# A change to a kernel

A Trainium2 kernel in raw Bass. Each change is traced through the code before it is run; then its result is given, and at the end why.

## The inputs

From the reference program:

~~~python
kernel_name = 'mk_decoder_postln_d1_seqx_r4_e75f2b'
~~~

The reference program's inputs, by name, type and shape:

~~~text
x: float32 [8, 256, 256]
ctx_1024: float32 [8, 256, 256]
L0_attn_in_proj_w: float32 [2, 1024, 256]
L0_attn_conv_w: float32 [2, 512, 4]
L0_attn_conv_b: float32 [2, 512]
L0_attn_x_proj_w: float32 [2, 144, 512]
L0_attn_dt_proj_w: float32 [2, 512, 16]
L0_attn_dt_proj_b: float32 [2, 512]
L0_attn_A_log: float32 [2, 512, 64]
L0_attn_D_skip: float32 [2, 512]
L0_attn_out_proj_w: float32 [2, 256, 512]
L0_xattn_Wk: float32 [256, 256]
L0_xattn_Wv: float32 [256, 256]
L0_xattn_bv: float32 [256]
L0_xattn_Wq: float32 [256, 256]
L0_xattn_bq: float32 [256]
L0_xattn_Wo: float32 [256, 256]
L0_xattn_bo: float32 [256]
L0_ffn_gate_w: float32 [8, 256]
L0_ffn_w1: float32 [8, 1024, 256]
L0_ffn_b1: float32 [8, 1024]
L0_ffn_w2: float32 [8, 256, 1024]
L0_ffn_b2: float32 [8, 256]
~~~

## The kernel

This version passes the check below. Parts that the changes do not touch are left out, as marked.

~~~python
from collections import namedtuple
from contextlib import ExitStack
import numpy as np
from concourse import mybir
F32 = mybir.dt.float32
BF16 = mybir.dt.bfloat16
ALU = mybir.AluOpType
ACT = mybir.ActivationFunctionType
AX_X = mybir.AxisListType.X
P = 128
ROWS, L, D = 8, 256, 256
LAYERS, DI, S, R, TAPS = 2, 512, 64, 16, 4
E, HID = 8, 1024
KD = D // P
KI = DI // P
KL = L // P
KH = HID // P
PAIRS = KH // 2
BANK = 512
HALF = S // 2
EPS = 1e-5
CG = 4
NA, NH, NHC = 3, 3, 3
AHEAD = 2
LAG = 2
NW = 3
DT0 = S
ONE = DT0 + R
JOBS = [(0, 0)]
for _b in range(1, ROWS):
    JOBS += [(0, _b), (1, _b - 1)]
JOBS.append((1, ROWS - 1))
NJ = len(JOBS)
STEPS = NJ * S
JOB_OF = {job: n for n, job in enumerate(JOBS)}
def is_turned(i):
    return i % S % 3 == 2 and i > 12
TURNED = [i for i in range(STEPS) if is_turned(i)]
TURNED_TO = [sum(t < i for t in TURNED) for i in range(STEPS + 1)]
PLAIN_TO = [i - TURNED_TO[i] for i in range(STEPS + 1)]
Task = namedtuple("Task", "piece eng ns needs opens frees")
MM, TURN, EVICT, HALF_EVICT = 440, 125, 620, 470
WINDOW, PE_OVER, FIRST = 24, 0, 1500
def task(name, n, part, eng, ns, *needs, opens=None, frees=None):
    return Task((name, n, part), eng, ns, needs, opens, frees)
def tasks_pre(n):
    l, b = JOBS[n]
    src = () if l == 0 else (("next_copy", JOB_OF[0, b], 0),)
    before = ()
    if n >= 2:
        before = (("next", n - 2, 1),) if JOBS[n - 2][0] == 0 else (("proj", JOBS[n - 2][1], 1),)
    out = []
    for tc in range(KL):
        out += [task("z", n, tc, "PE", 4 * MM, *src, opens="G"),
                task("z_copy", n, tc, "ACT", EVICT, ("z", n, tc), frees=("z", n, tc))]
    for half in range(2):
        out.append(task("u", n, half, "PE", 4 * MM, *src, *before, opens="G"))
        for j in range(TAPS):
            needs = [("u", n, half)]
            if j > 0 or half > 0:
                needs.append(("tap", n, (half, j - 1) if j else (half - 1, TAPS - 1)))
            if half > 0 and j > 1:
                needs.append(("add_tap", n, (0, j - 1)))
            out.append(task("tap", n, (half, j), "ACT", 2 * HALF_EVICT, *needs, frees=("u", n, half) if j == TAPS - 1 else None))
            if j > 0:
                out.append(task("add_tap", n, (half, j), "POOL", 1200, ("tap", n, (half, j))))
    out += [task("silu", n, 0, "ACT", 4800, ("z_copy", n, 1), ("add_tap", n, (1, TAPS - 1))),
            task("c", n, 0, "PE", 4 * MM, ("silu", n, 0), opens="G"),
            task("c_copy", n, 0, "ACT", 400, ("c", n, 0), frees=("c", n, 0)),
            task("b", n, 0, "PE", 4 * MM, ("silu", n, 0), opens="G"),
            task("b", n, 1, "PE", 4 * MM, ("b", n, 0)),
            task("b_hi", n, 0, "ACT", 2 * EVICT, ("b", n, 1)),
            task("b_rest", n, 0, "DVE", 680, ("b_hi", n, 0), frees=("b", n, 0)),
            task("b_mid", n, 0, "ACT", EVICT, ("b_rest", n, 0)),
            task("b_rest2", n, 0, "POOL", 1200, ("b_mid", n, 0)),
            task("b_lo", n, 0, "ACT", 2 * EVICT, ("b_rest2", n, 0))]
    for half in range(2):
        chain = (("log", n, 0),) if half else ()
        out += [task("dt", n, half, "PE", 2 * MM, ("c_copy", n, 0), opens="G"),
                task("soft", n, half, "ACT", 2 * EVICT, ("dt", n, half), *chain),
                task("log", n, half, "ACT", EVICT, ("soft", n, half)),
                task("dt_end", n, half, "DVE", 680, ("log", n, half), frees=("dt", n, half)),
                task("dtu", n, half, "POOL", 1300, ("dt_end", n, half), *((("dtu", n, 0),) if half else ()))]
    return out + (tasks_turned(n) if n else [])
def tasks_turned(n):
    out = [task("b_turn", n, 0, "PE", 4 * TURN, ("b_hi", n, 0), opens="G"),
            task("bT_copy", n, 0, "ACT", 330, ("b_turn", n, 0), frees=("b_turn", n, 0))]
    for tc in range(KL):
        out += [task("dtu_turn", n, tc, "PE", KI * TURN, ("dtu", n, 1), opens="G"),
                task("dtu_copy", n, tc, "ACT", EVICT, ("dtu_turn", n, tc), frees=("dtu_turn", n, tc))]
    out.append(task("skip", n, 0, "ACT", 4 * HALF_EVICT, ("dtu", n, 1), ("c_copy", n, 0), ("b_hi", n, 0)))
    return out
def tasks_post(n):
    l, b = JOBS[n]
    out = []
    for half in range(2):
        out += [task("turn", n, half, "PE", 4 * TURN, ("gate", n), opens="G"),
                task("g_copy", n, half, "ACT", EVICT, ("turn", n, half), frees=("turn", n, half))]
    copied = ("g_copy", n, 0), ("g_copy", n, 1)
    if l == 0:
        out += [task("next", n, 0, "PE", 4 * MM, *copied, opens="G"),
                task("next", n, 1, "PE", 4 * MM, ("next", n, 0)),
                task("next_copy", n, 0, "ACT", EVICT, ("next", n, 1), frees=("next", n, 0))]
    else:
        out += [task("proj", b, 0, "PE", 4 * MM, *copied, opens="G"),
                task("proj", b, 1, "PE", 4 * MM, ("proj", b, 0)),
                task("resid1", b, 0, "DVE", 2000, ("proj", b, 1), frees=("proj", b, 0)),
                task("rstd", b, 0, "POOL", 700, ("resid1", b, 0)),
                task("norm1", b, 0, "DVE", 800, ("rstd", b, 0))]
    return out
def tasks_row(b):
    out, last = [], []
    def then(name, part, eng, ns, *needs, **bank):
        out.append(task(name, b, part, eng, ns, *needs, *last, **bank))
        last[:] = [(name, b, part)]
    if b > 0:
        last.append(("b2_add", b - 1, 0))
    for name in "kv":
        then(name, 0, "PE", 4 * MM, opens="G")
        then(f"{name}_copy", 0, "ACT", EVICT, frees=(name, b, 0))
    then("x1_turn", 0, "PE", 4 * TURN, ("norm1", b, 0), opens="G")
    then("x1_copy", 0, "ACT", EVICT, frees=("x1_turn", b, 0))
    then("q", 0, "PE", 4 * MM, opens="G")
    then("q_copy", 0, "ACT", 2 * HALF_EVICT, frees=("q", b, 0))
    then("score", 0, "PE", 4 * MM, opens="G")
    then("max", 0, "DVE", 900)
    then("prob", 0, "ACT", 1300, frees=("score", b, 0))
    then("prob_norm", 0, "DVE", 1000)
    then("p_turn", 0, "PE", 4 * TURN, opens="G")
    then("p_copy", 0, "ACT", EVICT, frees=("p_turn", b, 0))
    then("av", 0, "PE", 4 * MM, opens="G")
    then("av_copy", 0, "ACT", 2 * HALF_EVICT, frees=("av", b, 0))
    then("o", 0, "PE", 3 * MM, opens="G")
    then("o", 1, "PE", 3 * MM)
    then("resid2", 0, "DVE", 2000, frees=("o", b, 0))
    then("rstd", 1, "POOL", 700)
    then("norm2", 0, "DVE", 800, *((("add", b - 1, 0),) if b > 0 else ()))
    then("x2_turn", 0, "PE", 4 * TURN, opens="G")
    then("x2_copy", 0, "ACT", EVICT, *((("add", b - 2, E - 1),) if b > 1 else ()), frees=("x2_turn", b, 0))
    then("logit", 0, "PE", 900, opens="G")
    then("logit_max", 0, "DVE", 350, frees=("logit", b, 0))
# ... lines 142 to 145 left out
    then("weights", 0, "DVE", 900)
    then("w_turn", 0, "PE", 250, opens="G")
    then("w_copy", 0, "ACT", 370, frees=("w_turn", b, 0))
    then("b2", 0, "PE", 2 * MM, opens="G")
    then("b2_add", 0, "DVE", 700, frees=("b2", b, 0))
    return out
def tasks_experts(b):
    out, last = [], ()
    pairs = [(e, p) for e in range(E) for p in range(PAIRS)]
    for q, (e, p) in enumerate(pairs):
        for i in range(2):
            out.append(task("hid", b, (e, p, i), "PE", 2 * MM, ("b2_add", b, 0), *((("hid", b, (e, p, 0)),) if i else ()),
                            opens=None if i else "G"))
        used = (("out", b, (*pairs[q - 2], 1)),) if q >= 2 else ()
        out.append(task("relu", b, (e, p), "ACT", 2 * HALF_EVICT, ("hid", b, (e, p, 1)), *used, frees=("hid", b, (e, p, 0))))
        for i in range(2):
            out.append(task("out", b, (e, p, i), "PE", 2 * MM, ("relu", b, (e, p)), *last, opens="M" if p == i == 0 else None))
            last = (("out", b, (e, p, i)),)
        if p == PAIRS - 1:
            needs = (("add", b, e - 1),) if e else ()
            out.append(task("add", b, e, "DVE", 860, ("out", b, (e, p, 1)), *needs, frees=("out", b, (e, 0, 0))))
    out += [task("bn3", b, 0, "DVE", 1400, ("add", b, E - 1)),
            task("rstd", b, 2, "POOL", 700, ("bn3", b, 0)),
            task("norm3", b, 0, "DVE", 800, ("rstd", b, 2))]
    return out
class Schedule:
    SLACK = {"PE": 1500, "ACT": 3000, "DVE": 100, "POOL": 1500}
    def __init__(self):
        self.beside = {i: [] for i in range(-AHEAD, STEPS + LAG)}
        self.head, self.tail = [], []
        self.turn, self.filled, self.bank_at = {}, {}, {"G": 0.0, "M": 0.0}
        self.at = dict.fromkeys(("PE", "ACT", "DVE", "POOL"), 0.0)
        self.done, self.chains = {}, [tasks_pre(0), [], []]
        self.run_off(self.head, "GM", "M")
        self.chains[0] += tasks_turned(0)
        self.at = dict.fromkeys(self.at, max(self.at.values()))
        self.loop()
        self.bank_at.update(dict.fromkeys(("U0", "U1", "B0", "B1"), max(self.at.values())))
        self.run_off(self.tail, ("G", "U0", "U1"), ("M", "B0", "B1"))
        self.span = max(self.at.values())
    def best_bank(self, which):
        return min((k for k in which if self.bank_at[k] is not None), key=lambda k: self.bank_at[k], default=None)
    def start(self, t, banks):
        if any(x not in self.done for x in t.needs):
            return None, None
        at = max([self.at[t.eng]] + [self.done[x] + 60 for x in t.needs])
        if not t.opens:
            return at, None
        k = self.best_bank(banks[t.opens])
        return (None, None) if k is None else (max(at, self.bank_at[k] + 60), k)
    def place(self, chain, t, at, k, where):
        chain.remove(t)
        where.append(t.piece)
        self.at[t.eng] = self.done[t.piece] = at + t.ns
        if k:
            self.turn[t.piece] = k, self.filled.get(k, 0)
            self.filled[k] = self.filled.get(k, 0) + 1
            self.bank_at[k] = None
        if t.frees:
            self.bank_at[self.turn[t.frees][0]] = at + t.ns
    def run_off(self, where, small, sums):
        banks = {"G": small, "M": sums}
        while any(self.chains):
            ready = []
            for rank, chain in enumerate(self.chains):
                for t in chain[:WINDOW]:
                    at, k = self.start(t, banks)
                    if at is not None:
                        ready.append((at, rank, chain, t, k))
            at, _, chain, t, k = min(ready, key=lambda r: r[:2])
            self.place(chain, t, at, k, where)
    def fill(self, where, limit):
        banks = {"G": "G", "M": "M"}
        while True:
            ready = []
            for rank, chain in enumerate(self.chains):
                for t in chain[:WINDOW]:
                    at, k = self.start(t, banks)
                    if at is not None and at <= self.at[t.eng] + self.SLACK[t.eng] and at + t.ns <= limit[t.eng] + (FIRST if rank == 0 and t.eng == "ACT" else 0):
                        ready.append((at + 2000 * rank, rank, chain, t, at, k))
            if not ready:
                return
            _, _, chain, t, at, k = min(ready, key=lambda r: r[:2])
            self.place(chain, t, at, k, where)
    def loop(self):
        at = self.at
        fill_end, scan_end, decay_end, c_end, sum_end = ({} for _ in range(5))
        never = at["PE"]
        def fill_x(i):
            at["PE"] = fill_end[i] = max(at["PE"], scan_end.get(i - 2, never), scaled.get(i, 0)) + (1050 if is_turned(i) else 240)
        def decay(i):
            if i < STEPS:
                if is_turned(i):
                    before = TURNED[TURNED_TO[i] - 1] if TURNED_TO[i] else None
                    at["ACT"] = scaled[i] = max(at["ACT"], fill_end.get(before, never)) + 1270
                at["ACT"] = decay_end[i] = max(at["ACT"], scan_end.get(i - NA, never)) + 1700
        scaled = {}
        fill_x(0)
        for i in range(-AHEAD, 0):
            decay(i + AHEAD)
        for i in range(-1, STEPS + LAG):
            n, s = divmod(i, S)
            j = i - LAG
            if i >= 0:
                if j >= 0 and j % S == 0 and i + 1 < STEPS:
                    fill_x(i + 1)
                if j >= 0:
                    at["PE"] = sum_end[j] = max(at["PE"], c_end[j]) + 1050 * (2 if j % S == S - 1 else 1)
                if i + 1 < STEPS and (i + 1) not in fill_end:
                    fill_x(i + 1)
                decay(i + AHEAD)
                if j >= S and j % S == 0 or j == STEPS - 1:
                    g = j // S - (j < STEPS - 1)
                    at["DVE"] = self.done["gate", g] = max(at["DVE"], sum_end[g * S + S - 1]) + 1250
            if i + 1 < STEPS:
                begin = max(at["DVE"], fill_end[i + 1]) + (0 if is_turned(i + 1) else 1180)
                at["DVE"] = max(begin, decay_end[i + 1], c_end.get(i + 1 - NH, never)) + 1120
            if 0 <= i < STEPS:
                at["POOL"] = c_end[i] = max(at["POOL"], scan_end[i], sum_end.get(i - NHC, never)) + 2380
            if i >= 0:
                if s == LAG and n > 0:
                    self.chains[0] += tasks_post(n - 1)
                if s == LAG + 1 or i == 1:
                    if n + 1 < NJ and i != LAG + 1:
                        self.chains[0] += tasks_pre(n + 1)
                    if n > 0 and n <= NJ and JOBS[n - 1][0] == 1:
                        self.chains[1] += tasks_row(JOBS[n - 1][1])
                        self.chains[2] += tasks_experts(JOBS[n - 1][1])
                then = at["DVE"] + 1120
                room = then - 1050 - (1050 if is_turned(i + 2) else 240) + PE_OVER
                limit = {"PE": room if i + 1 < STEPS else 1e12, "ACT": then + 500, "POOL": then + 600,
                         "DVE": at["DVE"] + 2100 if i + 1 < STEPS and not is_turned(i + 1) else 0}
                self.fill(self.beside[i], limit)
            if i + 1 < STEPS:
# ... lines 280 to 285 left out
    def __init__(self, eng):
        self.eng, self.passed = eng, {}
    def wait_ge(self, sem, value):
        if value > self.passed.get(sem, 0):
            self.eng.wait_ge(sem, value)
            self.passed[sem] = value
class Own:
    def __init__(self, sem):
        self.sem, self.value = sem, 0
    def mark(self, made):
        made.then_inc(self.sem, 1)
        self.value += 1
def decoder_block(nc, io, out):
    plan = Schedule()
    turn = plan.turn
    with ExitStack() as ctx:
        def sb(name, shape, dt=F32):
            return ctx.enter_context(nc.sbuf_tensor(name, shape, dt))
        def psum(name, shape):
            return ctx.enter_context(nc.psum_tensor(name, shape, F32))
        def sem(name):
            return ctx.enter_context(nc.semaphore(name))
        psY = psum("psY", [P, KL, DI])
        psX = [psum(f"psX{i}", [P, KI, L]) for i in range(2)]
        psG = [psum(f"psG{i}", [P, BANK]) for i in range(2)]
        bank = {"G": psG[0], "M": psG[1]}
# ... lines 312 to 314 left out
        w_in = sb("w_in", [P, LAYERS, KD, 2 * DI])
        w_x = sb("w_x", [P, LAYERS, KI, 6 * HALF + S + R])
        w_dt = sb("w_dt", [P, LAYERS, DI])
        w_out = sb("w_out", [P, LAYERS, KI, D])
        negA = sb("negA", [P, LAYERS, KI, S])
        conv_w = sb("conv_w", [P, LAYERS, KI, TAPS + 1])
        dskip = sb("dskip", [P, LAYERS, KI])
        w_att = sb("w_att", [P, 4, KD, D])
        b_att = sb("b_att", [P, 2, KD])
# ... lines 324 to 332 left out
        xin = [sb(f"xin{i}", [P, KD, L]) for i in range(LAYERS)]
        scratch = sb("scratch", [P, KI, L])
        u = [sb(f"u{i}", [P, KI, L]) for i in range(2)]
        sz = [sb(f"sz{i}", [P, KL, DI]) for i in range(2)]
        dt = [sb(f"dt{i}", [P, KI, L]) for i in range(2)]
        dtu = [sb(f"dtu{i}", [P, KI, L]) for i in range(2)]
        dtuT = [sb(f"dtuT{i}", [P, KL, DI]) for i in range(2)]
        xs = sb("xs", [P, KL, DI])
# ... lines 341 to 344 left out
        bmid = sb("bmid", [3 * HALF, 2, L], BF16)
        dA = [sb(f"dA{i}", [P, KI, L]) for i in range(NA)]
        h = [sb(f"h{i}", [P, KI, L]) for i in range(NH)]
        hC = [sb(f"hC{i}", [P, KI, L]) for i in range(NHC)]
        cb = [sb(f"cb{i}", [P, CG, L]) for i in range(2)]
        gT = sb("gT", [P, KL, DI])
# ... lines 351 to 354 left out
        c_dram = [nc.dram_tensor(f"c_dram{i}", [S, L], F32, kind="Internal").ap() for i in range(2)]
# ... lines 356 to 384 left out
        set_up, exp_A, neg_A = sem("set_up"), sem("exp_A"), sem("neg_A")
        decay, times_b, scanned, times_c, summed = sem("decay"), sem("times_b"), sem("scanned"), sem("times_c"), sem("summed")
        x_in, scaled, y_done, gated = sem("x_in"), sem("scaled"), sem("y_done"), sem("gated")
        tapped_by, tap_added, silued = sem("tapped_by"), sem("tap_added"), sem("silued")
        b_hi_done, b_mid_done, b_rest2_done, b_lo_done = sem("b_hi"), sem("b_mid"), sem("b_rest2"), sem("b_lo")
        b_kept, skipped, logged, dtu_done = sem("b_kept"), sem("skipped"), sem("logged"), sem("dtu_done")
        var_done, rstd_done, normed = ([sem(f"{k}{i}") for i in range(3)] for k in ("var", "rstd", "normed"))
        max_done, prob_done, lexp_done, weights_done = sem("max"), sem("prob_done"), sem("lexp"), sem("weights_done")
        out_pair = sem("out_pair")
        v_own, s_own = sem("v_own"), sem("s_own")
        SETUP = 5 + 1 + 2 + E + NA
        WEIGHTS = 7
        def source(l, b):
            return xin[l]
        def weights_at(b, e, p):
            return (b * E + e) * PAIRS + p
        pairs = [(b, e, p) for b in range(ROWS) for e in range(E) for p in range(PAIRS)]
        block = ctx.enter_context(nc.Block())
        @block.sync
        def _(eng):
            on = Waits(eng)
            def load_row(b):
                if b >= 1:
                    k, at = turn["u", JOB_OF[0, b - 1], 1]
                    on.wait_ge(full[k], at + 1)
                eng.dma_start(source(0, b)[:, :, :], io["xT"][b]).then_inc(xT_in, 16)
            def load_pair(at):
                if at >= NW:
                    on.wait_ge(out_pair, at - NW + 1)
                b, e, p = pairs[at]
                eng.dma_start(wexp[at % NW][:, :], io["w_exp"][e, p]).then_inc(wexp_in[at % NW], 16)
            def load_c(group):
                n, at = group * CG // S, group * CG % S
                on.wait_ge(c_out, 16 * (n + 1))
                on.wait_ge(times_c, (group - 1) * CG)
                src = c_dram[n % 2][at:at + CG, :].rearrange("(a s) t -> a s t", a=1)
                eng.dma_start(cb[group % 2][:, :, :], src.to_broadcast([P, CG, L])).then_inc(c_in[group % 2], 16)
            def small_work(pieces):
                for name, n, part in pieces:
                    if name == "z" and part == 0 and n > 0 and JOBS[n][0] == 0:
                        load_row(JOBS[n][1])
                    elif name == "c_copy":
# ... lines 427 to 431 left out
                    elif name == "turn" and part == 0 and JOBS[n][0] == 1:
# ... lines 433 to 435 left out
                        eng.dma_start(xrow[:, :, :], io["x"][b]).then_inc(xrow_in, 16)
                    elif name == "out" and part[2] == 1:
                        at = weights_at(n, *part[:2]) + NW
                        if at < len(pairs):
                            load_pair(at)
# ... lines 441 to 454 left out
            for i in range(STEPS):
                if i % CG == CG - 1 and i // CG + 2 < STEPS // CG:
                    load_c(i // CG + 2)
                small_work(plan.beside[i])
# ... lines 459 to 462 left out
        def _(eng):
            on = Waits(eng)
            own = Own(set_up)
            def add_tap(n, half, j):
                at = scratch[:, 2 * half:2 * half + 2, j:]
                if j < TAPS - 1:
                    on.wait_ge(tapped_by, (2 * n + half) * (TAPS - 1) + j + 1)
                else:
                    k, filling = turn["u", n, half]
                    on.wait_ge(free[k], filling + 1)
                on.wait_ge(tap_added, (2 * n + half) * (TAPS - 1) + j - 1)
                eng.tensor_tensor(at, at, tapped[(half * (TAPS - 1) + j - 1) % 4][:, :, :L - j], ALU.add).then_inc(tap_added, 1)
            def small_work(pieces):
                for name, n, part in pieces:
                    if name == "add_tap":
                        add_tap(n, *part)
                    elif name == "b_rest2":
# ... lines 480 to 482 left out
                        eng.tensor_tensor(brest, brest, bmid[:, :, :], ALU.subtract).then_inc(b_rest2_done, 1)
                    elif name == "dtu":
                        k, at = turn["dt", n, part]
                        c = slice(2 * part, 2 * part + 2)
                        on.wait_ge(free[k], at + 1)
                        on.wait_ge(scanned, 2 * S * (n - 1))
                        eng.tensor_tensor(dtu[n % 2][:, c, :], dt[n % 2][:, c, :], u[n % 2][:, c, :],
                                          ALU.mult).then_inc(dtu_done, 1)
                    elif name == "rstd":
                        on.wait_ge(var_done[part], n + 1)
# ... lines 493 to 514 left out
            for i in range(STEPS):
# ... lines 516 to 518 left out
                on.wait_ge(summed, i - NHC + 1)
                eng.tensor_tensor(hC[i % NHC][:, :, :], h[i % NH][:, :, :], cw.to_broadcast([P, KI, L]),
                                  ALU.mult).then_inc(times_c, 1)
                small_work(plan.beside[i])
            small_work(plan.tail)
        @block.scalar
        def _(eng):
            on = Waits(eng)
            own = Own(s_own)
            def two(k):
                return bank[k][:, :].rearrange("p (a t) -> p a t", a=2)
            def evict(piece, dst, bias=None):
                k, at = turn[piece]
                on.wait_ge(full[k], at + 1)
                if bias is None:
                    eng.activation(dst, two(k), ACT.Copy).then_inc(free[k], 1)
                else:
                    eng.activation(dst[:, 0, :], bank[k][:, 0:L], ACT.Identity, bias=bias[:, 0:1])
                    eng.activation(dst[:, 1, :], bank[k][:, L:2 * L], ACT.Identity, bias=bias[:, 1:2]).then_inc(free[k], 1)
            def small_work(pieces):
                for name, n, part in pieces:
# ... lines 540 to 544 left out
                    elif name == "tap":
# ... lines 546 to 550 left out
                        if j > 0:
                            on.wait_ge(tap_added, 2 * n * (TAPS - 1) + max(0, nth - 3))
                        for i in range(2):
                            c = 2 * half + i
# ... lines 555 to 616 left out
                    elif name == "skip":
                        on.wait_ge(dtu_done, 2 * (n + 1))
                        for c in range(KI):
                            made = eng.activation(u[n % 2][:, c, :], u[n % 2][:, c, :], ACT.Identity,
                                                  scale=dskip[:, JOBS[n][0], c:c + 1])
                        made.then_inc(skipped, 1)
                    elif name == "g_copy":
                        k, at = turn["turn", n, part]
                        on.wait_ge(full[k], at + 1)
                        on.wait_ge(logged, 2 * min(n + 2, NJ))
                        k2, at2 = turn["dt", min(n + 1, NJ - 1), 1]
                        on.wait_ge(free[k2], at2 + 1)
                        eng.activation(g[:, 2 * part:2 * part + 2, :], two(k), ACT.Copy).then_inc(free[k], 1)
                    elif name == "next_copy":
                        l, b = JOBS[n]
                        evict(("next", n, 0), source(1, b)[:, :, :])
                    elif name == "k_copy":
                        evict(("k", n, 0), kT[:, :, :])
                    elif name == "v_copy":
                        evict(("v", n, 0), vv[:, :, :])
                    elif name == "x1_copy":
                        evict(("x1_turn", n, 0), x1T[:, :, :])
                    elif name == "q_copy":
                        evict(("q", n, 0), qT, bias=b_att[:, 0, :])
                    elif name == "prob":
                        k, at = turn["score", n, 0]
                        scale = float(D) ** -0.5
                        on.wait_ge(max_done, n + 1)
                        for tc in range(KL):
                            made = eng.activation(prob[:, tc, :], bank[k][:, tc * L:(tc + 1) * L], ACT.Exp, scale=scale,
                                                  bias=nm[:, tc:tc + 1], accum_out=rsum[:, tc:tc + 1])
                        made.then_inc(free[k], 1)
                    elif name == "p_copy":
                        evict(("p_turn", n, 0), x1T[:, :, :])
                    elif name == "av_copy":
                        evict(("av", n, 0), qT, bias=b_att[:, 1, :])
                    elif name == "x2_copy":
                        evict(("x2_turn", n, 0), x2T[n % 2][:, :, :])
                    elif name == "logit_exp":
                        k, at = turn["logit", n, 0]
                        on.wait_ge(free[k], at + 1)
                        eng.activation(gl[:, 0, :, :], gl[:, 1, :, :], ACT.Exp).then_inc(lexp_done, 1)
                    elif name == "w_copy":
                        k, at = turn["w_turn", n, 0]
                        on.wait_ge(full[k], at + 1)
                        eng.activation(combT, bank[k][0:E, 0:L], ACT.Copy).then_inc(free[k], 1)
                    elif name == "relu":
                        e, p = part
                        k, at = turn["hid", n, (e, p, 0)]
                        on.wait_ge(full[k], at + 1)
                        for i in range(2):
                            made = eng.activation(hid[p % 2][:, i, :], bank[k][:, i * L:(i + 1) * L], ACT.Relu,
                                                  bias=b1[:, e, 2 * p + i:2 * p + i + 1])
                        made.then_inc(free[k], 1)
            def scale_row(i):
                n, s, at = i // S, i % S, TURNED_TO[i]
                if at >= 1:
                    on.wait_ge(x_in, TURNED[at - 1] + 1)
                k, filling = turn["dtu_turn", n, KL - 1]
                on.wait_ge(free[k], filling + 1)
                for tc in range(KL):
                    made = eng.activation(xs[:, tc, :], dtuT[n % 2][:, tc, :], ACT.Identity,
                                          scale=bT[n % 2][:, tc, s:s + 1])
                made.then_inc(scaled, 1)
            eng.dma_start(negA[:, :, :, :], io["A_log"]).then_inc(a_in, 16)
            eng.dma_start(dskip[:, :, :], io["D_skip"]).then_inc(a_in, 16)
            for dst, name in ((w_out[:, :, :, :], "w_out"), (w_att[:, :, :, :], "w_att"), (b_att[:, :, :], "b_att"),
                              (bo_row[:, :], "bo"), (w_gate[:, :, :], "w_gate"), (b1[:, :, :], "b1"), (b2[:, :], "b2")):
                eng.dma_start(dst, io[name]).then_inc(later_in, 16)
            eng.preload_act_table_set("natural_log_exp_and_others")
            on.wait_ge(a_in, 32)
            eng.activation(negA[:, :, :, :], negA[:, :, :, :], ACT.Exp).then_inc(exp_A, 1)
            on.wait_ge(first_in, 32)
            small_work(plan.head)
            for i in range(-AHEAD, STEPS):
                j = i + AHEAD
                if j < STEPS:
                    n, s = j // S, j % S
                    if is_turned(j):
                        scale_row(j)
                    k, at = turn["dt", n, 1]
                    on.wait_ge(neg_A, 1)
                    on.wait_ge(set_up, SETUP + 1)
                    on.wait_ge(free[k], at + 1)
                    on.wait_ge(scanned, 2 * (j - NA + 1))
                    for c in range(KI):
                        made = eng.activation(dA[j % NA][:, c, 1:L], dt[n % 2][:, c, 1:L], ACT.Exp,
                                              scale=negA[:, JOBS[n][0], c, s:s + 1])
                    made.then_inc(decay, 1)
                small_work(plan.beside[i])
            on.wait_ge(later_in, 16 * WEIGHTS)
            small_work(plan.tail)
        @block.vector
        def _(eng):
            on = Waits(eng)
            own = Own(v_own)
            def two(k):
                return bank[k][:, :].rearrange("p (a t) -> p a t", a=2)
            def times_wide_b(i):
                n, x = i // S, psX[i % 2]
                on.wait_ge(dtu_done, 2 * (n + 1))
                on.wait_ge(x_in, i + 1)
                for f in range(2):
                    on.wait_ge(times_b, 2 * PLAIN_TO[i] + f)
                    eng.tensor_tensor(x[:, 2 * f:2 * f + 2, :], dtu[n % 2][:, 2 * f:2 * f + 2, :],
                                      x[:, KI - 1:KI, :].to_broadcast([P, 2, L]), ALU.mult).then_inc(times_b, 1)
            def scan(i, f):
                if is_turned(i):
                    on.wait_ge(x_in, i + 1)
                else:
                    on.wait_ge(times_b, 2 * PLAIN_TO[i] + f + 1)
                on.wait_ge(decay, i + 1)
                on.wait_ge(times_c, i - NH + 1)
                eng.tensor_tensor_scan(h[i % NH][:, 2 * f:2 * f + 2, :].rearrange("p c t -> p (c t)"),
                                       dA[i % NA][:, 2 * f:2 * f + 2, :].rearrange("p c t -> p (c t)"),
                                       psX[i % 2][:, 2 * f:2 * f + 2, :].rearrange("p c t -> p (c t)"), 0.0,
                                       ALU.mult, ALU.add).then_inc(scanned, 1)
            def gate(n):
                if n > 0:
                    on.wait_ge(full["G"], turn["turn", n - 1, 1][1] + 1)
                if n + 1 < NJ:
                    on.wait_ge(tap_added, (n + 2) * 2 * (TAPS - 1))
                    on.wait_ge(b_lo_done, n + 2)
                on.wait_ge(silued, n + 1)
                for tc in range(KL):
                    on.wait_ge(y_done, KL * n + tc + 1)
                    eng.tensor_tensor(gT[:, tc, :], psY[:, tc, :], sz[n % 2][:, tc, :], ALU.mult).then_inc(gated, 1)
            def moments(src, i):
                for tc in range(KL):
                    on.wait_ge(v_own, own.value)
                    own.mark(eng.bn_stats(stats[:, tc, :], src[:, tc, :]))
                    on.wait_ge(v_own, own.value)
                    own.mark(eng.bn_aggr(mv[i][:, tc, :], stats[:, tc, :]))
                on.wait_ge(v_own, own.value)
                eng.tensor_scalar(mv[i][:, :, 1], mv[i][:, :, 1], EPS, None, ALU.add).then_inc(var_done[i], 1)
            def normalize(b, src, dst, i):
                on.wait_ge(rstd_done[i], b + 1)
                for tc in range(KL):
                    made = eng.tensor_scalar(dst[:, tc, :], src[:, tc, :], mv[i][:, tc, 0:1], rs[i][:, tc:tc + 1],
                                             ALU.subtract, ALU.mult)
                made.then_inc(normed[i], 1)
            def residual(piece, dst, add):
                k, at = turn[piece]
                on.wait_ge(full[k], at + 1)
                eng.tensor_tensor(dst[:, :, :], two(k), add[:, :, :], ALU.add).then_inc(free[k], 1)
                on.wait_ge(free[k], at + 1)
            def add_expert(b, e):
                k, at = turn["out", b, (e, 0, 0)]
                base = x2 if e == 0 else acc
                on.wait_ge(out_pair, weights_at(b, e, PAIRS - 1) + 1)
                if e == 0:
                    on.wait_ge(y_out, 16 * b)
                    k2, at2 = turn["b2", b, 0]
                    on.wait_ge(free[k2], at2 + 1)
                else:
                    k2, at2 = turn["out", b, (e - 1, 0, 0)]
                    on.wait_ge(free[k2], at2 + 1)
                for tc in range(KL):
                    made = eng.scalar_tensor_tensor(out=acc[:, tc, :], in0=bank[k][:, tc * D:(tc + 1) * D],
                                                    scalar=weight[b % 2][:, tc, e:e + 1], in1=base[:, tc, :],
                                                    op0=ALU.mult, op1=ALU.add)
                made.then_inc(free[k], 1)
            pr, w0, key, hot1, hot2 = (gl[:, i, :, :] for i in range(5))
            def m(i):
                return small[:, 24 + 2 * i:26 + 2 * i]
            def wide_e(x):
                return x.rearrange("p (c e) -> p c e", e=1).to_broadcast([P, KL, E])
            def top(src, hot, at):
                own.mark(eng.tensor_reduce(m(at), src, AX_X, ALU.max))
                on.wait_ge(v_own, own.value)
                own.mark(eng.tensor_tensor(key, src, wide_e(m(at)), ALU.is_equal))
                on.wait_ge(v_own, own.value)
                own.mark(eng.tensor_tensor(key, key, rank[:, :, :], ALU.mult))
                on.wait_ge(v_own, own.value)
                own.mark(eng.tensor_reduce(m(5), key, AX_X, ALU.max))
                on.wait_ge(v_own, own.value)
                own.mark(eng.tensor_tensor(hot, key, wide_e(m(5)), ALU.is_equal))
                on.wait_ge(v_own, own.value)
            def small_work(pieces):
                for name, n, part in pieces:
# ... lines 797 to 802 left out
                    elif name == "dt_end":
# ... lines 804 to 808 left out
                        eng.scalar_tensor_tensor(out=dt[n % 2][:, c, :], in0=two(k), scalar=0.0, in1=scratch[:, c, :],
                                                 op0=ALU.max, op1=ALU.add).then_inc(free[k], 1)
                    elif name == "resid1":
                        on.wait_ge(xrow_in, 16 * (n + 1))
                        residual(("proj", n, 0), xrow, xrow)
                        moments(xrow, 0)
                    elif name == "norm1":
                        normalize(n, xrow, x1, 0)
                    elif name == "max":
                        k, at = turn["score", n, 0]
                        on.wait_ge(full[k], at + 1)
                        own.mark(eng.tensor_reduce(mx, two(k), AX_X, ALU.max))
                        on.wait_ge(v_own, own.value)
                        eng.tensor_scalar(nm, mx, -float(D) ** -0.5, None, ALU.mult).then_inc(max_done, 1)
                    elif name == "prob_norm":
                        k, at = turn["score", n, 0]
# ... lines 825 to 827 left out
                        for tc in range(KL):
                            made = eng.tensor_scalar(prob[:, tc, :], prob[:, tc, :], rinv[:, tc:tc + 1], None, ALU.mult)
                        made.then_inc(prob_done, 1)
                    elif name == "resid2":
# ... lines 832 to 839 left out
                    elif name == "logit_max":
                        k, at = turn["logit", n, 0]
                        lg = bank[k][:, 0:KL * E].rearrange("p (c e) -> p c e", c=KL)
                        on.wait_ge(full[k], at + 1)
                        own.mark(eng.tensor_reduce(m(0), lg, AX_X, ALU.max))
                        on.wait_ge(v_own, own.value)
                        eng.tensor_tensor(w0, lg, wide_e(m(0)), ALU.subtract).then_inc(free[k], 1)
                    elif name == "logit_sum":
# ... lines 848 to 851 left out
                        on.wait_ge(v_own, own.value)
                        own.mark(eng.tensor_tensor(pr, pr, wide_e(m(2)), ALU.mult))
                        on.wait_ge(v_own, own.value)
                    elif name == "top" and part == 0:
                        top(pr, hot1, 3)
                        own.mark(eng.scalar_tensor_tensor(out=w0, in0=hot1, scalar=-2.0, in1=pr, op0=ALU.mult, op1=ALU.add))
                        on.wait_ge(v_own, own.value)
                    elif name == "top":
                        top(w0, hot2, 4)
                    elif name == "weights":
                        hot = weight[n % 2][:, :, :]
                        own.mark(eng.tensor_tensor(hot, hot1, hot2, ALU.add))
                        on.wait_ge(v_own, own.value)
                        own.mark(eng.tensor_tensor(hot, hot, pr, ALU.mult))
                        own.mark(eng.tensor_tensor(m(6), m(3), m(4), ALU.add))
                        on.wait_ge(v_own, own.value)
                        own.mark(eng.reciprocal(m(7), m(6)))
                        on.wait_ge(v_own, own.value)
                        eng.tensor_tensor(hot, hot, wide_e(m(7)), ALU.mult).then_inc(weights_done, 1)
                    elif name == "b2_add":
                        on.wait_ge(normed[1], n + 1)
# ... lines 873 to 881 left out
            on.wait_ge(exp_A, 1)
            eng.tensor_scalar(negA[:, :, :, :], negA[:, :, :, :], -1.0, None, ALU.mult).then_inc(neg_A, 1)
            on.wait_ge(set_up, SETUP + 1)
            small_work(plan.head)
            for i in range(-1, STEPS + LAG):
                j = i - LAG
                if j >= S and j % S == 0 or j == STEPS - 1:
                    gate(j // S - (j < STEPS - 1))
                if i + 1 < STEPS:
# ... lines 891 to 899 left out
        def _(eng):
            on = Waits(eng)
            def product(dst, terms):
                for i, (lhs, rhs) in enumerate(terms):
                    made = eng.matmul(dst, lhs, rhs, start=i == 0, stop=i == len(terms) - 1)
                return made
            def open_bank(piece):
                k, at = turn[piece]
                on.wait_ge(free[k], at)
                if k[0] in "UB":
                    on.wait_ge(scanned, 2 * STEPS)
                return k, bank[k]
            def evicted(piece):
                k, at = turn[piece]
                on.wait_ge(free[k], at + 1)
            def spread_b(i):
                n, s = i // S, i % S
                on.wait_ge(set_up, SETUP + 1)
                on.wait_ge(b_lo_done, n + 1)
                on.wait_ge(scanned, 2 * (i - 1))
                eng.matmul(psX[i % 2][:, KI - 1, :], sel[:, s % HALF:s % HALF + 1].to_broadcast([3 * HALF, P]), bparts[n % 2][:, s // HALF, :],
                           start=True, stop=True).then_inc(x_in, 1)
            def turn_x(i):
                at = TURNED_TO[i]
                on.wait_ge(scaled, at + 1)
                on.wait_ge(scanned, 2 * (i - 1))
                for c in range(KI):
                    for tc in range(KL):
                        made = eng.transpose(psX[i % 2][:, c, tc * P:(tc + 1) * P], xs[:, tc, c * P:(c + 1) * P], ident[:, :])
                made.then_inc(x_in, 1)
            def fill_x(i):
                if is_turned(i):
                    turn_x(i)
                else:
                    spread_b(i)
            def sum_states(i):
                n, s = i // S, i % S
                if s == 0:
                    on.wait_ge(gated, 2 * n)
                on.wait_ge(times_c, i + 1)
                for tc in range(KL):
                    for c in range(KI):
                        made = eng.matmul(psY[:, tc, c * P:(c + 1) * P], hC[i % NHC][:, c, tc * P:(tc + 1) * P], ident[:, :],
                                          start=s == 0 and c == 0, stop=False, is_transpose=True, skip_group_check=True)
                made.then_inc(summed, 1)
            def add_skip(n):
                on.wait_ge(skipped, n + 1)
                for tc in range(KL):
                    for c in range(KI):
                        made = eng.matmul(psY[:, tc, c * P:(c + 1) * P], u[n % 2][:, c, tc * P:(tc + 1) * P], ident[:, :],
                                          start=False, stop=True, is_transpose=True, skip_group_check=True)
                    made.then_inc(y_done, 1)
            def turn_rows(piece, src):
                k, dst = open_bank(piece)
                for d in range(KD):
                    for tc in range(KL):
                        made = eng.transpose(dst[:, d * L + tc * P:d * L + (tc + 1) * P], src[:, tc, d * P:(d + 1) * P], ident[:, :])
                made.then_inc(full[k], 1)
            def expert_out(b, e, p, i):
                k, _ = turn["out", b, (e, 0, 0)]
                kh, ath = turn["hid", b, (e, p, 0)]
                at = weights_at(b, e, p)
                on.wait_ge(free[kh], ath + 1)
                if p == i == 0:
# ... lines 964 to 968 left out
                if i == 1:
                    made.then_inc(out_pair, 1)
            WQ, WK, WV, WO = range(4)
            def small_work(pieces):
                for name, n, part in pieces:
# ... lines 974 to 992 left out
                    elif name == "c":
# ... lines 994 to 997 left out
                        product(dst[0:S + R, 0:L], [(w_x[:, l, c, 6 * HALF:6 * HALF + S + R], u[n % 2][:, c, :])
                                                    for c in range(KI)]).then_inc(full[k], 1)
                    elif name == "b":
                        l = JOBS[n][0]
# ... lines 1002 to 1160 left out
    def chunks(w):
        *lead, k, n = w.shape
        w = w.reshape(*lead, k // P, P, n)
        return c(np.moveaxis(w, -2, 0))
# ... lines 1165 to 1194 left out
def kernel(**inputs):
    import concourse.bacc as bacc
    from concourse.bass_utils import run_bass_kernel_spmd
    nc = bacc.Bacc("TRN2", target_bir_lowering=False, num_devices=1)
    arrays = {f"in_{n}": a for n, a in lay_out(inputs).items()}
    io = {n[3:]: nc.dram_tensor(n, a.shape, mybir.dt.from_np(a.dtype), kind="ExternalInput").ap()
          for n, a in arrays.items()}
    out = nc.dram_tensor("y", (ROWS, P, KL, D), F32, kind="ExternalOutput").ap()
    decoder_block(nc, io, out)
    r = run_bass_kernel_spmd(nc, [arrays], core_ids=[0])
    y = r.results[0]["y"]
    return np.ascontiguousarray(y.transpose(0, 2, 1, 3).reshape(ROWS, L, D))
~~~

## The check

Each version is built for the chip and then run in the instruction-level simulator with its race detector on. The run must end, and the outputs must be finite and agree with the reference within bounds. A version can fail by a data race, a semaphore race, a deadlock, NaN or inf, wrong values, a read of memory that it has not written, or a refusal by the build. The simulator fills memory that was never written with NaN and refuses most reads of bytes that still belong to an earlier tile.

## Change 1, to the kernel above

~~~diff
--- before.py
+++ after.py
@@ -34,13 +34,13 @@
 STEPS = NJ * S
 JOB_OF = {job: n for n, job in enumerate(JOBS)}
 def is_turned(i):
-    return i % S % 3 == 2 and i > 12
+    return i % 5 in (1, 3) and i > 12
 TURNED = [i for i in range(STEPS) if is_turned(i)]
 TURNED_TO = [sum(t < i for t in TURNED) for i in range(STEPS + 1)]
 PLAIN_TO = [i - TURNED_TO[i] for i in range(STEPS + 1)]
 Task = namedtuple("Task", "piece eng ns needs opens frees")
-MM, TURN, EVICT, HALF_EVICT = 440, 125, 620, 470
-WINDOW, PE_OVER, FIRST = 24, 0, 1500
+MM, TURN, EVICT, HALF_EVICT = 260, 130, 620, 450
+WINDOW, PE_OVER, FIRST, HOP = 24, 0, 1500, 120
 def task(name, n, part, eng, ns, *needs, opens=None, frees=None):
     return Task((name, n, part), eng, ns, needs, opens, frees)
 def tasks_pre(n):
@@ -188,11 +188,11 @@
     def start(self, t, banks):
         if any(x not in self.done for x in t.needs):
             return None, None
-        at = max([self.at[t.eng]] + [self.done[x] + 60 for x in t.needs])
+        at = max([self.at[t.eng]] + [self.done[x] + HOP for x in t.needs])
         if not t.opens:
             return at, None
         k = self.best_bank(banks[t.opens])
-        return (None, None) if k is None else (max(at, self.bank_at[k] + 60), k)
+        return (None, None) if k is None else (max(at, self.bank_at[k] + HOP), k)
     def place(self, chain, t, at, k, where):
         chain.remove(t)
         where.append(t.piece)
@@ -716,15 +716,13 @@
                 n, x = i // S, psX[i % 2]
                 on.wait_ge(dtu_done, 2 * (n + 1))
                 on.wait_ge(x_in, i + 1)
-                for f in range(2):
-                    on.wait_ge(times_b, 2 * PLAIN_TO[i] + f)
-                    eng.tensor_tensor(x[:, 2 * f:2 * f + 2, :], dtu[n % 2][:, 2 * f:2 * f + 2, :],
-                                      x[:, KI - 1:KI, :].to_broadcast([P, 2, L]), ALU.mult).then_inc(times_b, 1)
+                eng.tensor_tensor(x[:, :, :], dtu[n % 2][:, :, :], x[:, KI - 1:KI, :].to_broadcast([P, KI, L]),
+                                  ALU.mult).then_inc(times_b, 1)
             def scan(i, f):
                 if is_turned(i):
                     on.wait_ge(x_in, i + 1)
                 else:
-                    on.wait_ge(times_b, 2 * PLAIN_TO[i] + f + 1)
+                    on.wait_ge(times_b, PLAIN_TO[i] + 1)
                 on.wait_ge(decay, i + 1)
                 on.wait_ge(times_c, i - NH + 1)
                 eng.tensor_tensor_scan(h[i % NH][:, 2 * f:2 * f + 2, :].rearrange("p c t -> p (c t)"),
~~~

### Trace

1. The diff, hunk by hunk.
 - `is_turned` goes from `i % S % 3 == 2` to `i % 5 in (1, 3)`, with `i > 12` kept. It selects turned or plain filling of psX, and moves TURNED, TURNED_TO and PLAIN_TO.
 - MM, TURN and HALF_EVICT change and HOP = 120 is new. These are planner times only.
 - `start` uses HOP in place of 60, so pieces may land in other `beside` lists.
 - `times_wide_b` becomes one `tensor_tensor` over all 4 slices of psX[i%2], with one increment of times_b. Its two times_b waits go.
 - `scan` waits for `PLAIN_TO[i] + 1`.

2. Names and sizes. HOP is defined at module level before `Schedule`. NJ = 1 + 14 + 1 = 16 and STEPS = 1024. psX[i] is [128, 4, 256] fp32, 4096 bytes, two banks. psY has 2 banks, psX 4 and psG 2, eight in all, and no allocation changes.

3. Is the wide product legal? Output and `x[:, KI-1:KI, :]` are in PSUM, while dtu is in SBUF. The Trainium skill's PSUM page allows a Vector instruction one PSUM tensor input, and there is exactly one here. The output is 4-byte. The later dims step along the partition only. The skill's errata page mentions single instructions reading several PSUM banks, which covers the read side. For a write across two banks it says nothing restrictive, and the tensor is contiguous. Broadcasting with step 0 to 4 rows has the form already used for 2.

4. Does the output destroy its own input? Slice 3 is both b and output. In ascending order, c = 0, 1, 2 read x[3, t] before any write to slice 3; at c = 3, element t is read for the product written to that same element. No read of x[3, t] comes after its write. The overlap caution concerns the two-port mode, which needs source and destination in SBUF and a single source; here there are two sources and PSUM. Values stay b·dtu on all four slices.

5. Which waits left with the loop? `times_b >= 2*PLAIN_TO[i]` ordered the op after earlier products; `+ 1` ordered the second half, which overwrites b, after the first half had read it. The second need vanishes with one instruction. For the first, the earlier user of psX[i%2] is step i-2. `spread_b(i)` waits `scanned >= 2*(i-1)`, meaning both scans of steps 0..i-2, and only then signals x_in; the product waits `x_in >= i+1`. For i = 15: scanned >= 28 covers scans 0..13, and 13 is the last user of psX[1]. Scans of step 14 use the other pair of banks.

6. Counts of times_b. Steps 0..12 are plain: product i raises it to i+1, and scan i waits PLAIN_TO[i]+1 = i+1. Step 13 is turned, with no increment. Step 14: PLAIN_TO = 13, product raises to 14, scan waits 14. Step 15 gives 15. Steps 16 and 18 are turned; 17 has PLAIN_TO = 17 - 2 = 15 and waits 16, reached by its own product. The last step, 1023, has 1023 % 5 = 3, is turned, and waits x_in 1024. Only DVE increments times_b in the printed lines, in its strict FIFO. Any wait on it in the omitted lines cannot be judged.

7. Both halves of the scan: `f = 0` and `f = 1` each wait the same times_b value, reached only by the full product. Each still increments scanned once, so 2 per step holds for PE, ACT and POOL.

8. Does xs, a single buffer, stand turned steps two apart? TURNED begins 13, 16, 18, 21, 23. `scale_row(18)` runs in ACT iteration 16 and waits `x_in >= TURNED[1] + 1 = 17`, the completion of turn_x(16). That fill needs scaled >= 2, raised by scale_row(16) in ACT iteration 14, and scanned >= 30, scans 0..14. Decay for 14 was issued in ACT iteration 12. Every dependency points backward, so no cycle appears. `turn_x(18)` waits scaled >= 3, which is scale_row(18) itself.

9. First turned step is now 13 instead of 14. `scale_row(13)` comes in ACT iteration 11 and waits for dtu_copy(0, 1), which ACT itself issues; it must lie in beside[10] or earlier. By hand with all clocks at 0 after the head (assuming the omitted part adds the second 1120 ns scan): at i = 0 ACT is at 5100 after decay(2); b_turn ends at 1000 on PE and bT_copy at 5430. dtu_turn(0) could start at 5550, more than 1000 + 1500, so it is put off. At i = 1 PE stands at 4180, so 5550 is within slack; it ends 6070, and dtu_copy(0), with `skip` ahead of it on ACT, ends near 9550. dtu_turn(1) could start at 9670, beyond 6070 + 1500. At i = 2 PE stands at 8650, so 9670 is within slack, and on a tie the earlier chain entry is taken, before z or u of job 1. dtu_copy(1) follows at about i = 2 or 3, leaving wide margin.

10. A turned step may now open a job. 128 % 5 = 3, so step 128 (job 2, s = 0) is turned; scale_row(128) is in ACT iteration 126, needing dtu_copy(2) by beside[125]. tasks_pre(2) joins at i = 67 in rank 0. Its ACT work is about 24 µs. A step averages roughly 0.6·3420 + 0.4·2240 ≈ 2950 ns on DVE, and ACT uses 1700 + 0.4·1270 ≈ 2210, leaving some 740 ns per step. That is around 35 steps, perhaps more with hops, out of 59. Rank 0 is preferred, so it fits, though `loop` is partly left out.

11. Does a turned first step lose a needed wait? `scan(128, f)` skips dtu_done and b_lo_done, but reads only psX, dA and writes h; those have x_in, decay and times_c waits. `gate` waits `b_lo_done >= n+2` itself. dtuT[0] rewritten for job 2: dtu_turn(2) on PE follows the last turn_x of job 0, which waited scaled; the copy needs full from that PE work, so ACT's old reads are ordered. dtu[n%2] is rewritten after `scanned >= 2*S*(n-1)`, which reaches back through the turned chain to PE's reads too.

12. Moved pieces. Bank use follows `turn`'s filling numbers through full and free, recomputed from the plan. Some buffers, such as x1 between resid2(b-1) and norm1(b), lean on planned order: norm1 needs only rstd. A row has about 128 steps before the next, but only about 64 before the last row, against some 35 chained pieces, so order should hold. The waits in omitted `small_work` lines cannot be checked.

13. Weighing. No printed line yields a fault. The riskiest new access is the product overwriting slice 3 while reading it, closed by reading and writing the same element last; bank reuse is closed by `on.wait_ge(scanned, 2 * (i - 1))` followed by x_in. Residual risk is a rescheduled piece meeting a hidden order assumption. The forecast is a pass.

Verdict before the run: it passes the check (chance of passing: 85 in 100).

### Result

The version failed with a data race.

~~~text
RaceCondition: Single-core race (core 0)
WRITE(hid0) without proper synchronization with prior op READ(hid0) which is PE instruction #5318, but this WRITE is only synchronized with PE instructions through #5317.
Prior Instruction I-27616 :  PE Matmult wait:S[free_M]>=14 out=[dt.float32@psG1_set:[[512, 128], [1, 256]]] in=[dt.float32@wexp1_set+512:[[1024, 128], [1, 256]], dt.float32@hid0_set:[[512, 128], [1, 128]]] start_tensor_calc=True stop_tensor_calc=False tile_size=(128, 128) tile_position=(0, 0) 
Current Instruction I-8089 : ACT Activation wait:S[full_G]>=155 out=[dt.float32@hid0_set:[[512, 128], [1, 256]]] in=[dt.float32@psG0_set:[[512, 128], [1, 256]], dt.float32@b1_set+20:[[64, 128], [1, 1]], 1, 0] func=ActivationFunctionType.Relu 
~~~

## Trying a fix

The message sets an ACT Relu write of `hid0`, waiting `full_G>=155`, against PE Matmult #5318, which reads `hid0` and waits `free_M>=14`; ACT knows PE only through #5317. The `b1` offset 20 decodes as e=2, p=2 (8 chunks per expert). The reader opens a sum, so it is likely pair (2, 0). `relu` reuses `hid[p % 2]` every two pairs, but waits only for its own hidden product. The plan's `used` need orders relu after `out` of pair q-2; it puts no such need on `hid` of q. PE may therefore issue that `hid` first, while the older `out` awaits bank M. The new planner times and HOP likely produced this order. Relu needs the completion of pair q-2, which `out_pair` counts; waiting in ACT keeps the new schedule.

~~~diff
--- before.py
+++ after.py
@@ -664,4 +664,5 @@
                         e, p = part
                         k, at = turn["hid", n, (e, p, 0)]
+                        on.wait_ge(out_pair, weights_at(n, e, p) - 1)
                         on.wait_ge(full[k], at + 1)
                         for i in range(2):
~~~

For pair index q, `out_pair >= q - 1` means pairs 0 to q-2 have finished, including both reads of the reused `hid`. PE alone raises the count, once per pair and in order, so later increments are harmless. Within a row the planner already places relu after that `out`; across rows the expert spacing should keep this order, with a small deadlock risk otherwise. Another moved piece that relies on planned order could still show a hidden race. Chance of passing: 82 in 100.

The patched version passed the check.

The pass confirms that the `out_pair` wait closes the reported race; the patched version was not run on a chip. It is a cure, and gives up only a Relu that starts before the older `out` has read its buffer. The wait also spans rows, where `used` (`q >= 2`) plans nothing for a row's first two pairs, so `tasks_experts` is a place to add that need. That both reads of `hid` end before the counted increment rests on left-out lines of `expert_out`; the message prints only the first of those matmuls. Which planner edit moved the order stays unproven.

## Why change 1 failed

A planned need emits no semaphore wait, and the Trainium skill's overview says that engines synchronize only through semaphores, so a chip could overwrite activations before PE reads them; that was not run there. Before the change `full[k]` most likely protected the Relu by queue order alone: PE had each `out` of pair q − 2 ahead of `hid` of pair q.

The trace in hindsight. Step 12 fell short. "Bank use follows `turn`'s filling numbers through full and free" is true of the banks but says nothing of SBUF buffers. Its one SBUF example was `x1`, where "order should hold" is not refuted by these runs. It never visited `hid`, although the whole `relu` branch, its `tasks_experts` needs and the matmuls' `opens="M"` were printed. Setting `*used` beside the branch's single wait shows a planned need with no semaphore.

The diff can move the order on PE through new times, HOP and more turned steps. Before each turned step the DVE limit in `beside[i]` is 0 (`is_turned(i + 1)`), so an `add` that frees M can come later. Step 13's claim that "No printed line yields a fault" is false. The counts for `times_b`, `x_in` and `xs` in steps 6 and 8 stand, and the patched version keeps those lines.

To carry over. When a change alters planner times or slots, compare each task's planned needs with the waits its emitter issues, above all for rotating SBUF buffers. A need without a wait of its own holds only if the waits or explicit drains that are issued, with the completion order of the engines, still put the earlier access before the later one, directly or through other engines.
